# A change to a kernel

A Trainium2 kernel in raw Bass. Each change is traced through the code before it is run; then its result is given, and at the end why.

## The inputs

From the reference program:

~~~python
kernel_name = 'mk_xattn_seq_d4_seqx_r8_5ddc14'
~~~

The reference program's inputs, by name, type and shape:

~~~text
x: float32 [4, 256, 256]
ctx_2048: float32 [4, 256, 256]
mask_BxS2_bf1: bool [4, 256]
mask_BxS2_ik0: int32 [4, 256]
mask_Bx1xSxS2_ff0: float32 [4, 1, 256, 256]
L0_xattn_ln1_scale: float32 [256]
L0_xattn_ln1_offset: float32 [256]
L0_xattn_wq1: float32 [256, 2048]
L0_xattn_bq1: float32 [2048]
L0_xattn_wk1: float32 [256, 2048]
L0_xattn_bk1: float32 [2048]
L0_xattn_wv1: float32 [256, 2048]
L0_xattn_bv1: float32 [2048]
L0_xattn_wo1: float32 [2048, 256]
L0_xattn_bo1: float32 [256]
L0_xattn_bias_k1: float32 [1, 1, 16, 128]
L0_xattn_bias_v1: float32 [1, 1, 16, 128]
L0_xattn_ln2_scale: float32 [256]
L0_xattn_ln2_offset: float32 [256]
L0_xattn_wq2: float32 [256, 2048]
L0_xattn_bq2: float32 [2048]
L0_xattn_wk2: float32 [256, 2048]
L0_xattn_bk2: float32 [2048]
L0_xattn_wv2: float32 [256, 2048]
L0_xattn_bv2: float32 [2048]
L0_xattn_wo2: float32 [2048, 256]
L0_xattn_bo2: float32 [256]
L0_xattn_bias_k2: float32 [1, 1, 16, 128]
L0_xattn_bias_v2: float32 [1, 1, 16, 128]
L0_xattn_ln_mlp_scale: float32 [256]
L0_xattn_ln_mlp_offset: float32 [256]
L0_xattn_w_fc1: float32 [256, 1024]
L0_xattn_b_fc1: float32 [1024]
L0_xattn_w_fc2: float32 [1024, 256]
L0_xattn_b_fc2: float32 [256]
L1_xattn_ln1_w: float32 [256]
L1_xattn_ln1_b: float32 [256]
L1_xattn_q_w: float32 [256, 256]
L1_xattn_q_b: float32 [256]
L1_xattn_k_w: float32 [256, 256]
L1_xattn_k_b: float32 [256]
L1_xattn_v_w: float32 [256, 256]
L1_xattn_v_b: float32 [256]
L1_xattn_cproj_w: float32 [256, 256]
L1_xattn_cproj_b: float32 [256]
L1_xattn_ln2_w: float32 [256]
L1_xattn_ln2_b: float32 [256]
L1_xattn_fc_w: float32 [256, 1024]
L1_xattn_fc_b: float32 [1024]
L1_xattn_proj_w: float32 [1024, 256]
L1_xattn_proj_b: float32 [256]
L2_xattn_q_w: float32 [256, 256]
L2_xattn_q_b: float32 [256]
L2_xattn_kv_w: float32 [256, 512]
L2_xattn_kv_b: float32 [512]
L2_xattn_out_w: float32 [256, 256]
L2_xattn_out_b: float32 [256]
L2_xattn_postnorm_w: float32 [256]
L2_xattn_mlp_w1: float32 [256, 1024]
L2_xattn_mlp_b1: float32 [1024]
L2_xattn_mlp_w2: float32 [1024, 256]
L2_xattn_mlp_b2: float32 [256]
L3_xattn_Wq: float32 [256, 256]
L3_xattn_bq: float32 [256]
L3_xattn_Wk: float32 [256, 64]
L3_xattn_bk: float32 [64]
L3_xattn_Wv: float32 [256, 64]
L3_xattn_bv: float32 [64]
L3_xattn_Wo: float32 [256, 256]
L3_xattn_bo: float32 [256]
L3_xattn_gamma: float32 [256]
L3_xattn_beta: float32 [256]
~~~

## The kernel

This version passes the check below. Parts that the changes do not touch are left out, as marked.

~~~python
from contextlib import ExitStack
import concourse.bass as bass
from concourse import mybir
F32 = mybir.dt.float32
F32R = mybir.dt.float32r
BF16 = mybir.dt.bfloat16
ALU = mybir.AluOpType
ACT = mybir.ActivationFunctionType
AX = mybir.AxisListType
NB = 4
# ... lines 11 to 16 stand in the diff
        self.sems, self.n, self.seen, self.last = {}, {}, {}, {}
        self.id = 0
    def sem(self, role):
# ... lines 20 to 23 left out
    def sig(self, ins, role, by=1):
        s = self.sem(role)
        ins.then_inc(s, by)
        self.n[role] += by
        self.last[role if by == 16 else role.split("_")[0]] = (role, self.n[role])
        return (role, self.n[role])
    def wait(self, eng, *marks):
        for m in marks:
            if m is None:
                continue
            key = (id(eng), m[0])
            if self.seen.get(key, 0) < m[1]:
                eng.wait_ge(self.sems[m[0]], m[1])
                self.seen[key] = m[1]
    def sb(self, stack, name, shape, dt=F32):
        self.id += 1
        return stack.enter_context(self.nc.sbuf_tensor(f"{name}_{self.id}", shape, dt))
def f32(ap):
    return ap.bitcast(F32)
# ... lines 43 to 62 left out
NCOL = _cols()
# ... lines 64 to 71 left out
def program(nc, x_in, ctx_in, mask1, mask2, mask3, wts, cols_in, rows_in, ident_in, out, upto=9):
    with ExitStack() as top:
        k = Ctx(nc, top)
        pe, act, dve, pool, sp = nc.tensor, nc.scalar, nc.vector, nc.gpsimd, nc.sync
        sig, wait = k.sig, k.wait
# ... lines 77 to 81 left out
        CTh = k.sb(top, "CTh", [128, 2, NB * TOK], F32R)
        CTl = k.sb(top, "CTl", [128, 2, NB * TOK], F32R)
        X = k.sb(top, "X", [128, NB * 2, 256])
        ident = k.sb(top, "ident", [128, 128])
        cols = k.sb(top, "cols", [128, NCOL])
        small = k.sb(top, "small", [128, 64])
        neghalf = small[:, 60:62]
        stage = k.sb(top, "stage", [128, 4, 512])
        B = [top.enter_context(nc.psum_tensor(f"bank{i}", [128, 512], F32)) for i in range(8)]
# ... lines 91 to 98 stand in the diff
                          f"ld_x{b}", 16)
        def all_wait(*marks):
            for e in (pe, act, dve, pool, sp):
                wait(e, *marks)
        nh = sig(dve.memset(neghalf, -0.5), "nh")
        chunks = {}
        def make_loader(stage, nst, tag):
            state = {"n": 0, "free": [None] * nst}
            def load(c, j):
                r = state["n"] % nst
                state["n"] += 1
                wait(sp, *(state["free"][r] or ()))
                mark = sig(sp.dma_start(stage[:, r, :], wts[c][:, 512 * j:512 * j + 512]), f"ld_w{tag}{r}", 16)
                return r, mark
            def pieces(c, slot, scale, ncol, free):
                done = chunks[c] = {"marks": []}
                def piece(j, r, mark):
                    src = stage[:, r, :]
                    hi = Wt[slot][:, 512 * j:512 * j + 512]
                    lo = Wt[slot][:, CH + 512 * j:CH + 512 * j + 512]
                    s = scale if j == 0 else 1.0
                    wait(act, mark, *free())
                    if s != 1.0:
                        h = sig(act.activation(hi, src, ACT.Identity, scale=s), "act_whi")
                    else:
                        h = sig(act.copy(hi, src), "act_whi")
                    wait(dve, mark, h)
                    if s != 1.0:
                        l = sig(dve.scalar_tensor_tensor(out=lo, in0=src, scalar=s, in1=f32(hi),
                                                         op0=ALU.mult, op1=ALU.subtract), "dve_wlo")
                    else:
                        l = sig(dve.tensor_tensor(lo, src, f32(hi), ALU.subtract), "dve_wlo")
                    done["marks"] = [h, l]
                    state["free"][r] = (h, l)
                return [(lambda j=j: load(c, j), lambda r, m, j=j: piece(j, r, m)) for j in range(ncol)]
            pieces.state = state
            return pieces
        pieces = make_loader(stage, 4, "a")
        queue, loaded = [], []
        def pop(n):
            for _ in range(n):
                if loaded:
                    mark, split = loaded.pop(0)
                    split(*mark)
            while queue and len(loaded) < 4:
                load, split = queue.pop(0)
                loaded.append((load(), split))
        def boundary():
            all_wait(*k.last.values())
        def ran(work):
            while True:
                try:
                    next(work)
                except StopIteration as end:
                    return end.value
        def advance(works):
            for work in list(works):
                if next(work, "end") == "end":
                    works.remove(work)
        def ln_norm(src, eps, rms, need, scr):
# ... lines 159 to 172 left out
            wait(pool, m, nh)
# ... lines 174 to 186 left out
        def ln_turning(xn_mark, bank, bank_free, dst_h, dst_l, dst_free, s_col, o_col, scr):
            wait(pe, xn_mark, bank_free, ld_id)
# ... lines 189 to 195 left out
            wait(dve, m, ld_cols)
# ... lines 197 to 203 left out
            done = m
# ... lines 205 to 214 left out
        def mm3(o, wh, wl, xh, xl, first, last, skip=False):
# ... lines 216 to 223 left out
        with ExitStack() as st:
# ... lines 225 to 239 left out
            pb = k.sb(st, "pb", [128, 2, 2, 32])
            pbT = k.sb(st, "pbT", [128, 256])
# ... lines 242 to 245 left out
            bqs = k.sb(st, "bqs", [128, 2, 16])
            bo = k.sb(st, "bo", [128, 256])
# ... lines 248 to 275 stand in the diff
                bvf = BVf[:].rearrange("p a b -> p (a b)")[:, 0:400]
                wait(dve, *scr.get("xn_free", ()), *bv_free)
                m = sig(dve.memset(bvf, 0.0), "dve_bv")
                wait(dve, m, ld_cols)
                m = sig(dve.tensor_tensor(bvf[:, 0:18 * 15 + 1:18], col("bias_v", a, 0, 16),
                                          col("bv", a, 0, 16), ALU.subtract), "dve_bv")
                m = sig(dve.tensor_copy(bvf[:, 16:16 + 17 * 15 + 1:17], col("bv", a, 0, 16)), "dve_bv")
                wait(dve, m)
                m = sig(dve.tensor_copy(BVh[:], bvf), "dve_bv")
                wait(dve, m)
                m = sig(dve.tensor_tensor(BVl[:], bvf, f32(BVh[:]), ALU.subtract), "dve_bv")
                scr["xn_free"] = (m,)
                prep["bv", a] = m
            def key_biases(a, bk_free):
                wait(dve, *bk_free)
                if a == 0:
                    m = sig(dve.memset(f32(BK[:]), 0.0), "dve_bk")
                    wait(dve, m)
                m = sig(dve.tensor_copy(BK[:, :, 0, 0], col("bias_k", a, 0, 16)), "dve_bk")
                wait(dve, m)
                prep["bk", a] = sig(dve.tensor_tensor(BK[:, :, 1, 0], col("bias_k", a, 0, 16),
                                                      f32(BK[:, :, 0, 0]), ALU.subtract), "dve_bk")
            def load_bo(a):
                wait(sp, *prep.get("bo_free", ()))
# ... lines 300 to 302 left out
            def g(name, i):
                return T.get((name, i))
            def dec(i):
                return i // 64, (i // 16) % 4, i % 16
            def prelude(a, b):
                n = a * 4 + b
                need = (ld_x[b],) if a == 0 else (x_done[b],)
                m = yield from ln_norm(X[:, 2 * b:2 * b + 2, :], 1e-5, False, need, scr)
                yield
                free = (g("qk", 16 * (n - 2) + 15),) if n >= 2 else ()
                r, marks = yield from ln_turning(m, MISC, T.get("misc_free"), hTh[:, n % 2], hTl[:, n % 2], free,
                                   lambda d: col("ln_s", a, d), lambda d: col("ln_o", a, d), scr)
                T["misc_free"] = r
                T["hT", n] = marks
                wait(pool, m, prep["bo", a])
                m = pool.tensor_tensor(X[:, 2 * b, :], X[:, 2 * b, :], bo[:], ALU.add)
                T["xb", n] = sig(pool.tensor_tensor(X[:, 2 * b + 1, :], X[:, 2 * b + 1, :], bo[:], ALU.add),
                                 "pool_xb")
                prep["bo_free"] = (T["xb", n],)
            def stA(i):
# ... lines 323 to 329 stand in the diff
                    mm3(QKB[:, 0:256], ws, wl, hTh[:, n % 2, d, :], hTl[:, n % 2, d, :], d == 0, d == 1)
                for d in range(2):
                    ws = Wt[p][:, 512 + d * 256 + o:512 + d * 256 + o + 128]
                    wl = Wt[p][:, CH + 512 + d * 256 + o:CH + 512 + d * 256 + o + 128]
                    m = mm3(QKB[:, 256:512], ws, wl, CTh[:, d, b * 256:b * 256 + 256],
                            CTl[:, d, b * 256:b * 256 + 256], d == 0, d == 1)
                T["qk", i] = sig(m, "pe_qk")
            def stA_ev(i):
                a, b, h = dec(i)
                j = i % 2
                wait(act, T["qk", i], g("s", i - 2), bqm)
                qh = sig(act.activation(QTh[:, j, :], QKB[:, 0:256], ACT.Identity, bias=bqs[:, a, h:h + 1]),
                         "act_qk")
                kh = sig(act.activation(KT[:, j, 0, 0:256], QKB[:, 256:512], ACT.Identity,
                                        bias=col("bk", a, h)), "act_qk")
                wait(dve, T["qk", i], g("s", i - 2), kh)
                dve.scalar_tensor_tensor(out=QTl[:, j, :], in0=QKB[:, 0:256], scalar=bqs[:, a, h:h + 1],
                                         in1=f32(QTh[:, j, :]), op0=ALU.add, op1=ALU.subtract)
                T["qk_lo", i] = sig(dve.scalar_tensor_tensor(
                    out=KT[:, j, 1, 0:256], in0=QKB[:, 256:512], scalar=col("bk", a, h),
                    in1=f32(KT[:, j, 0, 0:256]), op0=ALU.add, op1=ALU.subtract), "dve_qk")
            def key_column(i):
                a, b, h = dec(i)
                j = i % 2
                wait(pool, g("s", i - 2), prep["bk", a])
                T["bk", i] = sig(pool.tensor_copy(KT[:, j, :, 256:258], f32(BK[:, h])), "pool_bk")
# ... lines 356 to 361 stand in the diff
                    t0 = b * 256 + t * 128
                    m = mm3(VB[:, t * 256:t * 256 + 256], CTh[:, d, t0:t0 + 128], CTl[:, d, t0:t0 + 128],
                            Wt[p][:, 1024 + d * 256:1280 + d * 256],
                            Wt[p][:, CH + 1024 + d * 256:CH + 1280 + d * 256], d == 0, d == 1)
                if t == 1:
                    m = sig(m, "pe_v")
                    wait(act, m, g("o", i - 4))
                    vh = sig(act.copy(Vh[:, j], VB[:]), "act_v")
                    wait(dve, vh, g("o", i - 4))
                    T["v_lo", i - 1] = T["v_lo", i] = sig(
                        dve.tensor_tensor(Vl[:, j], VB[:].rearrange("p (a b) -> p a b", a=2), f32(Vh[:, j]),
                                          ALU.subtract), "dve_v")
            def stB(i):
                a, b, h = dec(i)
                j = i % 2
                wait(pe, T["qk_lo", i], T["bk", i], g("exp", i - 1))
# ... lines 378 to 395 left out
            def stB2(i):
# ... lines 397 to 400 left out
                wait(pool, T["rl", i], pb1, g("pbT", n - 2))
# ... lines 402 to 406 left out
            def stC(i):
                wait(pe, T["pn", i], g("pt_lo", i - 1), ld_id)
                for t in range(2):
                    for s in range(2):
                        m = pe.transpose(PTB[:, s * 256 + t * 128:s * 256 + t * 128 + 128],
                                         E[:, i % 3, t, s * 128:s * 128 + 128], ident[:])
                T["t", i] = sig(m, "pe_t")
                wait(act, T["t", i], g("o", i - 1))
                m = sig(act.copy(PTh[:], PTB[:]), "act_pt")
                wait(dve, m, g("o", i - 1))
                T["pt_lo", i] = sig(dve.tensor_tensor(PTl[:], PTB[:].rearrange("p (a b) -> p a b", a=2),
                                                      f32(PTh[:]), ALU.subtract), "dve_pt")
            def stD(i):
                a, b, h = dec(i)
                j, o = (i // 2) % 2, (h % 2) * 128
                wait(pe, T["pt_lo", i], T["v_lo", i], g("ot_lo", i - 1))
# ... lines 423 to 427 left out
                m = sig(act.copy(OTh[:], OTB[:, 0:256]), "act_ot")
                wait(dve, m, g("w", i - 1))
                T["ot_lo", i] = sig(dve.tensor_tensor(OTl[:], OTB[:, 0:256], f32(OTh[:]), ALU.subtract),
                                    "dve_ot")
# ... lines 432 to 438 stand in the diff
                for t in range(2):
                    m = mm3(accB[:, t * 256:t * 256 + 256], OTh[:, t * 128:t * 128 + 128],
# ... lines 441 to 443 left out
            def turn_pb(n):
                wait(pe, T["pn", 16 * n + 15], T.get("misc_free"))
                for t in range(2):
                    m = pe.transpose(MISC[0:32, t * 128:t * 128 + 128], pb[:, n % 2, t, :], ident[:])
                T["pbT", n] = m = sig(m, "pe_pbT")
                wait(act, m, g("cc", n - 1), pbz)
                T["misc_free"] = T["pbTs", n] = sig(act.copy(pbT[0:32, :], MISC[0:32, 0:256]),
                                                            "act_pbT")
            def close(n):
                wait(pe, T["pbTs", n], T["cst", n // 4])
                for t in range(2):
                    m = pe.matmul(accB[:, t * 256:t * 256 + 256], pbT[:, t * 128:t * 128 + 128], Cst[:],
                                  start=False, stop=True, skip_group_check=True)
                T["cc", n] = sig(m, "pe_cc")
                b = n % 4
                wait(dve, T["cc", n], T["xb", n])
                T["x", n] = x_done[b] = sig(dve.tensor_tensor(
                    X[:, 2 * b:2 * b + 2, :], accB[:].rearrange("p (a b) -> p a b", a=2),
                    X[:, 2 * b:2 * b + 2, :], ALU.add), "dve_x")
            def value_biases(a):
                wait(pe, prep["bv", a], T.get("misc_free"), *chunks[8 * a + 7]["marks"])
                for h in range(16):
                    o = 1536 + (h % 2) * 256
                    m = mm3(MISC[:, 0:256], BVh[:, 17 * h:17 * h + 128], BVl[:, 17 * h:17 * h + 128],
                            Wt[h // 2][:, o:o + 256], Wt[h // 2][:, CH + o:CH + o + 256], h == 0, h == 15)
# ... lines 469 to 488 stand in the diff
                    queue += pieces(2 + t // 2, 2 + t // 2, SC, 4, lambda: ())
                u = t - 54
                if u >= 0 and u % 2 == 0 and u // 2 < 8:
                    p = u // 2
                    queue += pieces(8 + p, p, SC, 4, lambda p=p: (T["w", 48 + 2 * p + 1],
                                                                      T["bvmm", 0]))
# ... lines 495 to 497 left out
                if u >= 0 and u % 2 == 0 and u // 2 < 6:
                    p = u // 2
                    queue += pieces(16 + p, p, QSCALE.get(16 + p, 1.0), 4,
                                    lambda p=p: (T["w", 112 + 2 * p + 1], T["bvmm", 1]))
                if t < NI:
                    stB(t)
                    pop(1)
# ... lines 505 to 509 left out
                if t < NI:
                    stV(t)
                    stB2(t)
                    pop(1)
# ... lines 514 to 517 left out
                    if (t - 3) % 16 == 15:
                        turn_pb((t - 3) // 16)
                if 3 <= t < NI + 3:
# ... lines 521 to 526 stand in the diff
                advance(preludes)
                if t % 16 == 6 and t // 16 < 7:
                    preludes.append(prelude((t // 16 + 1) // 4, (t // 16 + 1) % 4))
                if t % 64 == 13:
                    value_biases(t // 64)
                if t == 62:
                    key_biases(1, (T["bk", 63],))
            for p in range((NI + 4 - 118 + 1) // 2, 6):
                queue += pieces(16 + p, p, QSCALE.get(16 + p, 1.0), 4, lambda: (T["w", NI - 1],))
            boundary()
        def finish(src, *marks):
            wait(sp, *marks)
            fin = sig(sp.dma_start(out.rearrange("b (t p) d -> p (b t) d", p=128), src), "st", 16)
            wait(sp, fin)
        if upto == 0:
            finish(X[:], *x_done)
            return
        def mlp(m, gelu, wa, wb, row, src, rms, src_done):
            with ExitStack() as st:
# ... lines 546 to 552 left out
                F = B[0:2]
                A2 = [B[2:4], B[4:6]]
                M = [B[6], B[7]]
                T = {}
                b2m = sig(sp.dma_start(b2[:], rows_in[row]), "ld_b2", 16)
                def norm(b):
                    g, o, sc = b // 2, (b % 2) * 256, scr[b % 2]
                    m1 = yield from ln_norm(src[:, 2 * b:2 * b + 2, :], 1e-6 if rms else 1e-5, rms,
                                            (src_done[b],), sc)
                    wait(pool, m1, b2m, x_done[b])
                    for t in range(2):
                        z = sig(pool.tensor_tensor(X[:, 2 * b + t, :], X[:, 2 * b + t, :], b2[:], ALU.add),
# ... lines 565 to 567 left out
                    T["mf", b], T["hT", b] = yield from ln_turning(
                        m1, M[b % 2], T.get(("mf", b - 2)), hTh[:, g, :, o:o + 256],
                        hTl[:, g, :, o:o + 256], (), lambda d: col("m_s", m, d),
                        None if rms else (lambda d: col("m_o", m, d)), sc)
                def fc1(i):
                    g, f = i // 8, i % 8
                    wait(pe, *chunks[16 + wa]["marks"], *T["hT", 2 * g], *T["hT", 2 * g + 1],
                         T.get(("gelu", i - 2)))
                    for d in range(2):
                        o = d * 1024 + f * 128
                        z = mm3(F[i % 2][:], Wt[wa][:, o:o + 128], Wt[wa][:, CH + o:CH + o + 128],
                                hTh[:, g, d, :], hTl[:, g, d, :], d == 0, d == 1)
                    z = sig(z, "pe_f1")
                    wait(act, z, T.get(("gl", i - 2)))
                    T["gelu", i] = z = sig(act.activation(G[:, i % 2, :], F[i % 2][:], gelu,
                                                          bias=col("m_b1", m, f)), "act_gelu")
                    wait(dve, z, T.get(("f2", i - 2)))
                    z = sig(dve.tensor_copy(GH[:, i % 2, :], G[:, i % 2, :]), "dve_gh")
                    wait(dve, z)
                    T["gl", i] = sig(dve.tensor_tensor(GL[:, i % 2, :], G[:, i % 2, :],
                                                       f32(GH[:, i % 2, :]), ALU.subtract), "dve_gl")
                def fc2(i):
                    g, f = i // 8, i % 8
                    wait(pe, T["gl", i], *chunks[16 + wb]["marks"])
                    for t in range(4):
                        z = mm3(A2[g][t // 2][:, (t % 2) * 256:(t % 2) * 256 + 256],
                                GH[:, i % 2, t * 128:t * 128 + 128], GL[:, i % 2, t * 128:t * 128 + 128],
                                Wt[wb][:, f * 256:f * 256 + 256], Wt[wb][:, CH + f * 256:CH + f * 256 + 256],
                                f == 0 and t % 2 == 0, f == 7, skip=True)
                    T["f2", i] = sig(z, "pe_f2")
                    if f == 7:
                        for b in (2 * g, 2 * g + 1):
                            wait(dve, T["f2", i], T["xb", b])
                            x_done[b] = sig(dve.tensor_tensor(
                                X[:, 2 * b:2 * b + 2, :], A2[g][b % 2][:].rearrange("p (a b) -> p a b", a=2),
                                X[:, 2 * b:2 * b + 2, :], ALU.add), "dve_x")
                first = [norm(0), norm(1)]
                while first:
                    advance(first)
                pop(4)
                ahead = [norm(2)]
                for i in range(17):
                    if i == 1:
                        ahead.append(norm(3))
                    advance(ahead)
                    if i < 16:
                        fc1(i)
                    pop(1)
# ... lines 616 to 625 left out
        def heads(l, sl, mask_in):
            nh, d, nkv = {1: (16, 16, 16), 2: (16, 16, 16), 3: (32, 8, 8)}[l]
# ... lines 628 to 633 left out
            rep_h = nh // nkv
# ... lines 635 to 638 left out
            Y = X
            with ExitStack() as st:
# ... lines 641 to 643 left out
                Q = k.sb(st, "Q", [128, 2, nh, 256], BF16)
# ... lines 645 to 648 left out
                qF = k.sb(st, "qF", [128, 2, 256])
                kF = k.sb(st, "kF", [128, 2, 256])
# ... lines 651 to 657 stand in the diff
                OS = k.sb(st, "OS", [128, 2, nh // 4, 256])
                On = k.sb(st, "On", [128, 2, 256])
                rl = k.sb(st, "rl", [128, 2, nh])
# ... lines 661 to 666 left out
                SB, PTB, OB, PB, MB = B[0:2], B[2:4], B[4], B[5:7], B[7]
                T = {}
                ldv = sig(sp.dma_start(vb[:], rows_in[ROWS[f"vb{l}"]]), "ld_vb", 16)
                ldo = sig(sp.dma_start(ob[:], rows_in[ROWS[f"ob{l}"]]), "ld_ob", 16)
                if l == 3:
# ... lines 672 to 677 left out
                    ldg = sig(sp.dma_start(gam[:], rows_in[ROWS["gamma"]]), "ld_g", 16)
                    ldb = sig(sp.dma_start(bet[:], rows_in[ROWS["beta"]]), "ld_b", 16)
# ... lines 680 to 693 left out
                def parts(ps_mark, srcs, P_, Fr, tag, dst, sel, role, dst_free):
# ... lines 695 to 703 left out
                    F_, P = Fr[0:rows, 0:no, :], [P_[0:rows, q, 0:no] for q in range(3)]
                    free = T.get("dma" + tag, ((), (), ()))
                    made = [[], [], []]
                    def spread(part, ready):
                        wait(sp, ready, dst_free)
# ... lines 709 to 712 left out
                    wait(act, z, *free[0])
# ... lines 714 to 718 left out
                    wait(act, z, *free[1])
                    z = sig(act.copy(P[1], F_), "act_m" + tag)
                    spread(1, z)
                    wait(pool, z, *free[2])
# ... lines 723 to 726 left out
                def prep_turn(b):
                    free = T.get(("hfree", b - 1))
                    bank = PB[1]
                    if l == 1:
# ... lines 731 to 733 left out
                        T["pbq"], T["hT", b] = yield from ln_turning(T["xn", b], bank, T.get("pbq"), hTh[:], hTl[:], (free,),
                                                       lambda i: col("l_s", 1, i), lambda i: col("l_o", 1, i), scr)
                    else:
                        wait(pe, x_done[b], T.get("pbq"), ld_id)
                        for e in range(2):
                            for t in range(2):
                                z = pe.transpose(bank[:, e * 256 + t * 128:e * 256 + t * 128 + 128],
                                                 X[:, 2 * b + t, e * 128:e * 128 + 128], ident[:])
                        rd = z = sig(z, "pe_xT")
                        yield
                        wait(act, z, free)
                        h = sig(act.copy(hTh[:], bank[:]), "act_hhi")
                        yield
                        wait(dve, h, free)
                        lo = sig(dve.tensor_tensor(hTl[:], bank[:].rearrange("p (a b) -> p a b", a=2), f32(hTh[:]),
                                                   ALU.subtract), "dve_hlo")
                        T["pbq"] = lo
                        T["hT", b] = (h, lo)
                    wait(pool, rd, ldo, x_done[b])
                    for t in range(2):
                        z = sig(pool.tensor_tensor(Y[:, 2 * b + t, :], X[:, 2 * b + t, :], ob[:], ALU.add), "pool_xb")
                    T["xb", b] = z
                    yield
                def prep_q(b):
                    j = b % 2
                    ps = PB[1]
                    wait(pe, *T["hT", b], *chunks[c]["marks"], T.get("pbq"))
                    for m in range(2):
                        for e in range(2):
                            o = e * 256 + m * 128
                            z = mm3(ps[:, m * 256:m * 256 + 256], w[:, o:o + 128], w[:, CH + o:CH + o + 128],
                                    hTh[:, e, :], hTl[:, e, :], e == 0, e == 1)
                    z = T["hfree", b] = sig(z, "pe_q")
                    yield
                    T["Q", b] = yield from parts((z, qbm), [(m, 128, ps[:, m * 256:m * 256 + 256], qbs[:, m:m + 1], None)
                                                for m in range(2)], qP, qF, "q",
                                     lambda n: Q[n * d:n * d + d, j, :, :], qp, "dq", T.get(("S", b - 2)))
                    yield
                def prep_mask(b):
                    j = b % 2
                    if l == 3:
                        wait(sp, T.get(("mx", (b - 1) * nh - 1, 1)))
                        T["mask", b] = sig(sp.dma_start(M3[:, j], mask_in[b].rearrange("(t p) s -> p t s", p=128)),
                                           f"ld_m{j}", 16)
                        return
                    wait(sp, T.get(("mrep", b - 2)))
                    z = sig(sp.dma_start(mraw[:, j, :], mask_in[b]), f"ld_m{j}", 16)
# ... lines 781 to 787 left out
                    z = sig(dve.tensor_scalar(mrow[:, j, 0:256], mrep[:, j, :], 1.0, -BIG, ALU.subtract, ALU.mult),
                            "dve_mk")
                    wait(sp, z, T.get(("S", b - 2)))
                    T["mdma", b] = sig(sp.dma_start(K[96:97, j, :, :], mrow[0:nkv, j, :]), f"dm{j}", 16)
                def prep_k(b, half):
                    j = b % 2
                    rh, rl_ = ((CTh[:, :, b * 256:b * 256 + 256], CTl[:, :, b * 256:b * 256 + 256]) if half == 0
                               else (hTh[:], hTl[:]))
                    tag = "kq"[half]
                    ps = PB[half]
                    wait(pe, *chunks[c]["marks"], T.get("pb" + tag))
                    if half:
                        wait(pe, *T["hT", b])
                    for m in range(nm_t):
                        for e in range(2):
                            o = 512 + e * 256 + m * 128 if l != 3 else 1024 + e * 64
# ... lines 804 to 806 left out
                    if half:
# ... lines 808 to 810 left out
                    mul = mrep[:, j, :] if l != 3 and half == 0 else None
                    srcs = [(m, rows, ps[0:rows, m * 256:m * 256 + 256], col("kb", l, m)[0:rows], mul)
                            for m in range(nm_t)]
                    P_, Fr = (kP, kF) if half == 0 else (qP, qF)
                    T["K", b, half] = yield from parts((z, T["mrep", b]) if mul is not None else (z,), srcs, P_, Fr, tag,
                                     lambda n: K[n * d:n * d + d, j, :, half * 256:half * 256 + 256],
                                     kp, f"dk{half}", T.get(("S", b - 2)))
                    if half == 0:
                        T["kmul", b] = T["F" + tag]
                    yield
                def prep_v(b, half):
                    j = b % 2
                    lh, ll, t0 = (CTh, CTl, b * 256) if half == 0 else (hTh, hTl, 0)
                    tag = "kq"[half]
                    ps = PB[half]
                    wd = nkv * d
                    wait(pe, *chunks[c]["marks"], T.get("pb" + tag))
                    for t in range(2):
                        for e in range(2):
                            o = 1024 + e * 256 if l != 3 else 1152 + e * 64
                            s = slice(t0 + t * 128, t0 + t * 128 + 128)
                            z = mm3(ps[:, t * 256:t * 256 + wd], lh[:, e, s], ll[:, e, s], w[:, o:o + wd],
                                    w[:, CH + o:CH + o + wd], e == 0, e == 1)
                    z = sig(z, "pe_v" + tag)
                    if half:
# ... lines 836 to 838 left out
                    for t in range(2):
                        z = sig(dve.tensor_tensor(
                            V[:, j, 2 * half + t, :, 0:d],
                            ps[:, t * 256:t * 256 + wd].rearrange("p (h d) -> p h d", d=d),
                            vb[:, 0:wd].rearrange("p (h d) -> p h d", d=d), ALU.add), "dve_v")
                    T["pb" + tag] = z
                    T["V", b, half] = z
                def scores(b, h):
                    i, j = b * nh + h, b % 2
                    wait(pe, *T["Q", b], *T["K", b, 0], *ones)
                    if l != 3:
                        wait(pe, T["mdma", b])
                    if l == 2:
                        wait(pe, *T["K", b, 1])
                    for t in range(2):
                        if l == 2:
                            ps, o = SB[t], 0
                            wait(pe, T.get(("ex", i - 1, t)))
                        else:
                            ps, o = SB[i % 2], t * 256
                            wait(pe, T.get(("ex", i - 2, 1)), T.get(("mx", i - 2, 1)))
                        z = pe.matmul(ps[:, o:o + NK], Q[0:R, j, h, t * 128:t * 128 + 128], K[0:R, j, h // rep_h, :],
                                      start=True, stop=True)
                        if l == 2:
                            T["s", i, t] = sig(z, "pe_s")
                    if l != 2:
                        T["s", i, 0] = T["s", i, 1] = sig(z, "pe_s")
                    T["S", b] = T["s", i, 1]
                    r = i % 4
                    if l == 1:
                        wait(dve, T["s", i, 1], T.get(("ex", i - 4, 1)))
                        z = sig(dve.tensor_reduce(nm[:, r, :], SB[i % 2][:].rearrange("p (a b) -> p a b", a=2),
                                                  AX.X, ALU.max, negate=True), "dve_mx")
                        T["mx", i, 0] = T["mx", i, 1] = z
                    for t in range(2):
                        if l == 2:
                            wait(dve, T["s", i, t], T.get(("ex", i - 4, 1)))
                            T["mx", i, t] = sig(dve.tensor_reduce(nm[:, r, t:t + 1], SB[t][:], AX.X, ALU.max,
                                                                  negate=True), "dve_mx")
                        if l == 3:
                            wait(dve, T["s", i, 1], T["mask", b], T.get(("ex", i - 3, 1)))
                            T["mx", i, t] = sig(dve.tensor_tensor_reduce(
                                out=Em[:, i % 3, t, :], in0=SB[i % 2][:, t * 256:t * 256 + 256], in1=M3[:, j, t, :],
                                scale=-1.0, scalar=3.4e38, op0=ALU.add, op1=ALU.min,
                                accum_out=nm[:, r, t:t + 1]), "dve_mx")
                def exps(b, h):
                    i = b * nh + h
                    r = i % 4
                    for t in range(2):
                        wait(act, T["mx", i, t], T.get(("T", i - LAG - 1)))
                        if l == 3:
                            src = Em[:, i % 3, t, :]
                        elif l == 2:
                            src = SB[t][:]
                        else:
                            src = SB[i % 2][:, t * 256:t * 256 + 256]
                        T["ex", i, t] = sig(act.activation(E[:, i % (LAG + 1), t, :], src, ACT.Exp, bias=nm[:, r, t:t + 1],
                                                           scale=-1.0 if l == 3 else 1.0), "act_ex")
                def turn(b, h):
                    i = b * nh + h
                    wait(pe, T["ex", i, 1])
                    for u in range(nkt // 2):
                        n = i * (nkt // 2) + u
                        bank = PTB[n % 2]
                        wait(pe, T.get(("ev", n - 2)))
                        for t in range(2):
                            for s in range(2):
                                o = (2 * u + s) * 128
                                z = pe.transpose(bank[:, s * 256 + t * 128:s * 256 + t * 128 + 128],
                                                 E[:, i % (LAG + 1), t, o:o + 128], ident[:])
                        z = sig(z, "pe_T")
                        dst = PT[:, i % NPT, 2 * u:2 * u + 2, :]
                        src = bank[:].rearrange("p (a b) -> p a b", a=2)
                        if n % 2:
                            wait(act, z, T.get(("pv", (i - NPT) // 4)))
                            T["ev", n] = sig(act.copy(dst, src), "act_ev")
                        else:
                            wait(dve, z, T.get(("pv", (i - NPT) // 4)))
                            T["ev", n] = sig(dve.tensor_copy(dst, src), "dve_ev")
                    T["T", i] = z
                def pv(b, g):
                    i0, j = b * nh + 4 * g, b % 2
                    gi = i0 // 4
                    e0 = (i0 + 4) * (nkt // 2)
                    wait(pe, T["V", b, 0], T.get(("V", b, 1)), *[T["ev", n] for n in range(i0 * (nkt // 2), e0)], T.get(("os", gi - 1)))
                    for s in range(nkt):
                        for q in range(4):
                            z = pe.matmul(OB[32 * q:32 * q + 32, 0:256], V[:, j, s, (4 * g + q) // rep_h, :],
                                          PT[:, (i0 + q) % NPT, s, :], start=s == 0, stop=s == nkt - 1,
                                          skip_group_check=True)
                    z = T["pv", gi] = T["PV", b] = sig(z, "pe_pv")
                    wait(act, z, T.get(("post", b - 2)))
                    T["os", gi] = T["OS", b] = sig(act.copy(OS[:, j, g, :], OB[:, 0:256]), "act_os")
# ... lines 932 to 981 left out
                def last_norm(b):
# ... lines 983 to 992 left out
                    wait(sp, z)
                    T["sto", b] = sig(sp.dma_start(out[b].rearrange("(t p) d -> p t d", p=128), Yo[:, j]),
# ... lines 995 to 1005 left out
                preps = [prep_mask(0), from_queries(0), from_ctx(0)]
                while preps:
                    advance(preps)
                posts = []
                N = NB * nh
                for i in range(N + LAG + 2):
                    b, h = i // nh, i % nh
                    if h == 0 and b + 1 < NB:
# ... lines 1014 to 1034 stand in the diff
                    advance(posts)
                pop(12)
                if l == 3:
                    wait(sp, *[T["sto", b] for b in range(NB)])
# ... lines 1039 to 1043 left out
        if upto == 2:
            finish(X[:], *x_done)
            return
        mlp(1, ACT.Gelu_apprx_tanh, 3, 4, ROWS["b2_1"], X, False, x_done)
        if upto == 3:
            finish(X[:], *x_done)
# ... lines 1050 to 1053 left out
        queue += pieces(22, 6, 1.0, 4, lambda: ())
# ... lines 1055 to 1063 left out
def layouts(i):
    import numpy as np
    A = {n: np.asarray(v) for n, v in i.items()}
    def dt(w):
        return w.reshape(2, 128, -1).transpose(1, 0, 2)
    chunks = []
# ... lines 1070 to 1084 left out
    chunks.append(np.concatenate([dt(w).reshape(128, 512) for w in (
        dh(A["L1_xattn_q_w"], 16, 128), dh(A["L1_xattn_k_w"], 16, 128), A["L1_xattn_v_w"],
        A["L1_xattn_cproj_w"])], 1))
    chunks += mlp(A["L1_xattn_fc_w"], A["L1_xattn_proj_w"])
    kv = A["L2_xattn_kv_w"]
    chunks.append(np.concatenate([dt(w).reshape(128, 512) for w in (
        dh(A["L2_xattn_q_w"], 16, 128), dh(kv[:, 0::2], 16, 128), kv[:, 1::2], A["L2_xattn_out_w"])], 1))
# ... lines 1092 to 1113 left out
    cols = np.ascontiguousarray(np.concatenate(cs, 1))
# ... lines 1115 to 1121 left out
    m1 = np.ascontiguousarray(np.broadcast_to(A["mask_BxS2_bf1"].view(np.uint8)[:, None, :], (4, 128, 256)))
# ... lines 1123 to 1128 left out
def kernel(**inputs):
# ... lines 1130 to 1134 left out
    for name, a in layouts(inputs).items():
        arrays[f"in_{name}"] = a
        args.append(nc.dram_tensor(f"in_{name}", a.shape, mybir.dt.from_np(a.dtype), kind="ExternalInput").ap())
# ... lines 1138 to 1141 left out
~~~

## The check

Each version is built for the chip and then run in the instruction-level simulator with its race detector on. The run must end, and the outputs must be finite and agree with the reference within bounds. A version can fail by a data race, a semaphore race, a deadlock, NaN or inf, wrong values, a read of memory that it has not written, or a refusal by the build. The simulator fills memory that was never written with NaN and refuses most reads of bytes that still belong to an earlier tile.

## Change 1, to the kernel above

~~~diff
--- before.py
+++ after.py
@@ -11,6 +11,9 @@
 TOK = 256
 CH = 2048
 NSLOT = 8
+ORDER = {1: "TSXPAB", 2: "TSXPAB", 3: "TSXPAB"}
+XL = {1: 0, 2: 0, 3: 0}
+LAGS = {1: 3, 2: 2, 3: 3}
 class Ctx:
     def __init__(self, nc, stack):
         self.nc, self.stack = nc, stack
@@ -91,8 +94,6 @@
         def col(name, i, j=0, n=1):
             at = COLS[name, i][0] + j
             return cols[:, at:at + n]
-        ld_id = sig(sp.dma_start(ident[:], ident_in), "ld_id", 16)
-        ld_cols = sig(sp.dma_start(cols[:], cols_in), "ld_cols", 16)
         ld_x = [None] * NB
         def load_x(b):
             ld_x[b] = sig(sp.dma_start(X[:, 2 * b:2 * b + 2, :], x_in[b].rearrange("(t p) d -> p t d", p=128)),
@@ -248,28 +249,39 @@
             scr = ln_scratch(st)
             SC = 1.0 / float(128.0 ** 0.5)
             accB, S0, S1, QKB, VB, PTB, OTB, MISC = B
-            ldc, ct = [], []
-            for r in range(4):
-                ldc.append(sig(sp.dma_start(stage[:, r, :], ctx_in[128 * (r // 2):128 * (r // 2) + 128,
-                                                                   512 * (r % 2):512 * (r % 2) + 512]),
-                               f"ld_c{r}", 16))
+            def inits():
+                z1 = sig(pool.memset(pb[:], 0.0), "pool_ini")
+                wait(pool, z1)
+                m1 = sig(pool.memset(pb[:, :, :, 16:17], 1.0), "pool_ini")
+                wait(pool, m1)
+                return m1, sig(pool.memset(pbT[:], 0.0), "pool_ini")
+            ct = [[], []]
+            def ctx_pieces(half):
+                cc = slice(512 * half, 512 * half + 512)
+                def load(d):
+                    state = pieces.state
+                    r = state["n"] % 4
+                    state["n"] += 1
+                    wait(sp, *(state["free"][r] or ()))
+                    return r, sig(sp.dma_start(stage[:, r, :], ctx_in[128 * d:128 * d + 128, cc]), f"ld_wa{r}", 16)
+                def split(d, r, mark):
+                    wait(act, mark)
+                    h = sig(act.copy(CTh[:, d, cc], stage[:, r, :]), "act_ct")
+                    wait(dve, mark, h)
+                    lo = sig(dve.tensor_tensor(CTl[:, d, cc], stage[:, r, :], f32(CTh[:, d, cc]), ALU.subtract),
+                             "dve_ct")
+                    ct[half] += [h, lo]
+                    pieces.state["free"][r] = (h, lo)
+                return [(lambda d=d: load(d), lambda r, m, d=d: split(d, r, m)) for d in range(2)]
             load_x(0)
-            for r in range(4):
-                cc = slice(512 * (r % 2), 512 * (r % 2) + 512)
-                wait(act, ldc[r])
-                h = sig(act.copy(CTh[:, r // 2, cc], stage[:, r, :]), "act_ct")
-                wait(dve, ldc[r], h)
-                l = sig(dve.tensor_tensor(CTl[:, r // 2, cc], stage[:, r, :], f32(CTh[:, r // 2, cc]),
-                                          ALU.subtract), "dve_ct")
-                ct += [h, l]
-                pieces.state["free"][r] = (h, l)
-            wait(dve, ld_cols)
-            z1 = sig(dve.memset(pb[:], 0.0), "dve_ini")
-            wait(dve, z1)
-            pb1 = sig(dve.memset(pb[:, :, :, 16:17], 1.0), "dve_ini")
-            pbz = sig(dve.memset(pbT[:], 0.0), "dve_ini")
-            for a in range(2):
-                bqm = sig(dve.tensor_scalar(bqs[:, a, :], col("bq", a, 0, 16), SC, None, ALU.mult), "dve_ini")
+            ld_id = sig(sp.dma_start(ident[:], ident_in), "ld_id", 16)
+            ld_cols = sig(sp.dma_start(cols[:], cols_in), "ld_cols", 16)
+            queue += ctx_pieces(0)
+            queue += pieces(0, 0, SC, 4, lambda: ())
+            queue[5:5] = ctx_pieces(1)
+            queue += pieces(1, 1, SC, 4, lambda: ())
+            pop(0)
+            pb1, pbz = inits()
             BVf = scr["xn"]
             prep = {}
             def consts(a, bv_free):
@@ -323,7 +335,7 @@
                 a, b, h = dec(i)
                 c, p, o = 8 * a + h // 2, h // 2, (h % 2) * 128
                 n, j = 4 * a + b, i % 2
-                wait(pe, *chunks[c]["marks"], *T["hT", n], *ct, g("qk_lo", i - 1))
+                wait(pe, *chunks[c]["marks"], *T["hT", n], *ct[b // 2], g("qk_lo", i - 1))
                 for d in range(2):
                     ws = Wt[p][:, d * 256 + o:d * 256 + o + 128]
                     wl = Wt[p][:, CH + d * 256 + o:CH + d * 256 + o + 128]
@@ -356,6 +368,7 @@
             def stV(i):
                 a, b, h = dec(i)
                 p, j, t = h // 2, (i // 2) % 2, i % 2
+                wait(pe, *chunks[8 * a + p]["marks"])
                 if t == 0:
                     wait(pe, g("v_lo", i - 2))
                 for d in range(2):
@@ -432,7 +445,7 @@
             def stE(i):
                 a, b, h = dec(i)
                 n, p = i // 16, h // 2
-                wait(pe, T["ot_lo", i])
+                wait(pe, T["ot_lo", i], *chunks[8 * a + p]["marks"])
                 if h == 0:
                     wait(pe, g("x", n - 1))
                 o = 1536 + (h % 2) * 256
@@ -469,20 +482,27 @@
                 T["bvmm", a] = m = sig(m, "pe_cst")
                 wait(act, m, g("cc", 4 * a - 1))
                 T["misc_free"] = T["cst", a] = sig(act.copy(Cst[:], MISC[:, 0:256]), "act_cst")
-            consts(0, ())
-            key_biases(0, ())
             load_bo(0)
-            queue += pieces(0, 0, SC, 4, lambda: ())
-            pop(0)
-            ran(prelude(0, 0))
-            queue += pieces(1, 1, SC, 4, lambda: ())
             for b in range(1, NB):
                 load_x(b)
-            pop(4)
-            pop(2)
+            first = prelude(0, 0)
+            next(first)
+            pop(1)
+            next(first)
+            pop(1)
+            wait(dve, ld_cols)
+            for a in range(2):
+                bqm = sig(dve.tensor_scalar(bqs[:, a, :], col("bq", a, 0, 16), SC, None, ALU.mult), "dve_ini")
+            next(first)
+            pop(1)
+            next(first)
+            pop(1)
+            ran(first)
+            key_biases(0, ())
             stA(0)
             stA_ev(0)
             key_column(0)
+            pop(1)
             preludes = []
             for t in range(NI + 4):
                 if t < 12 and t % 2 == 0:
@@ -521,6 +541,8 @@
                     stD(t - 3)
                 if 2 <= t < NI + 2:
                     stC(t - 2)
+                if t == 1:
+                    consts(0, ())
                 if t == 50:
                     consts(1, (T["bvmm", 0],))
                     load_bo(1)
@@ -651,7 +673,7 @@
                 NPT = 5 if l == 2 else 6
                 hTh = k.sb(st, "hTh", [128, 2, 256], F32R)
                 hTl = k.sb(st, "hTl", [128, 2, 256], F32R)
-                LAG = 2 if l == 2 else 3
+                LAG = LAGS[l]
                 E = k.sb(st, "E", [128, LAG + 1, 2, NK])
                 PT = k.sb(st, "PT", [128, NPT, nkt, 256])
                 nm = k.sb(st, "nm", [128, 4, 2])
@@ -1014,21 +1036,24 @@
                         while preps:
                             advance(preps)
                         preps = [prep_mask(b + 1), from_queries(b + 1), from_ctx(b + 1)]
-                    if 0 <= i - LAG < N:
-                        turn((i - LAG) // nh, (i - LAG) % nh)
-                    if i < N:
-                        scores(b, h)
-                        exps(b, h)
-                    v = i - LAG - 1
-                    if 0 <= v < N and v % 4 == 3:
-                        pv(v // nh, (v % nh) // 4)
+                    for op in ORDER[l]:
+                        if op == "T" and 0 <= i - LAG < N:
+                            turn((i - LAG) // nh, (i - LAG) % nh)
+                        if op == "S" and i < N:
+                            scores(b, h)
+                        if op == "X" and XL[l] <= i < N + XL[l]:
+                            exps((i - XL[l]) // nh, (i - XL[l]) % nh)
+                        v = i - LAG - 1
+                        if op == "P" and 0 <= v < N and v % 4 == 3:
+                            pv(v // nh, (v % nh) // 4)
+                        if op == "A":
+                            advance(preps)
+                        if op == "B" and not (v >= 0 and v % nh == nh - 1):
+                            advance(posts)
                     if v >= 0 and v % nh == nh - 1:
                         while posts:
                             advance(posts)
                         posts.append(post(v // nh))
-                    else:
-                        advance(posts)
-                    advance(preps)
                     if h % 2 == 0:
                         pop(1)
                 while posts:
~~~

### Trace

1. Hunks in order.
 - Constants `ORDER`, `XL`, `LAGS`.
 - `ld_id`, `ld_cols` move from the top to after `load_x(0)`.
 - The context load and split becomes `ctx_pieces`, with `stage` slots shared with the weights, semaphores `ld_wa{r}`, and `ct` split in two halves. The `pb`/`pbT` memsets move to Pool under `pool_ini`. The queue is built as ctx half 0, chunk 0, ctx half 1 inserted at index 5, chunk 1.
 - `stA` waits on `ct[b // 2]`; `stV` and `stE` gain `chunks[...]["marks"]` waits.
 - The start sequence changes: `prelude(0, 0)` is stepped with `pop(1)` between, `bqs` is made there, `key_biases(0)` comes later, and `pop(4)`, `pop(2)` go.
 - `consts(0, ())` moves to t == 1.
 - `LAG = LAGS[l]`, and the heads loop runs over `ORDER[l]`.

2. Moved loads. `ld_id` and `ld_cols` are bound before `prelude(0, 0)` is stepped, and `ln_turning` looks them up in the enclosing scope when called. The new `bqs` lines have `wait(dve, ld_cols)` directly in front. `key_biases(0)` reads `col("bias_k", ...)` later on the same DVE queue, so that wait covers it. ACT reads `col("bk", a, h)` after waiting on `bqm`, which follows `ld_cols`. These hold.

3. Stage slots and `ld_wa{r}`. Could two DMAs share one semaphore in flight? `load` takes `r = state["n"] % 4` and waits on `state["free"][r]`. `pop` loads only `while queue and len(loaded) < 4`, so load n+4 is traced after split n, which sets `free[r]` to the ACT and DVE readers of that slot. The readers themselves waited on the earlier mark. One DMA at a time per slot semaphore; the reuse is ordered.

4. Pool memsets. `wait(pool, z1)` orders the ones after the zeros. `stB2` waits on `pb1` and `turn_pb` has `wait(act, m, g("cc", n - 1), pbz)`. SBUF memset is legal on Pool. Nothing is lost from the removed DVE block except `bqm`, which is recreated before `stA_ev(0)`.

5. Queue contents, run by hand. `ctx_pieces(0)` gives 2 entries and chunk 0 gives 4, six in all; `queue[5:5]` inserts two before the last of chunk 0. With chunk 1 the split order is: 1 c0d0, 2 c0d1, 3 w0j0, 4 w0j1, 5 w0j2, 6 c1d0, 7 c1d1, 8 w0j3, 9 w1j0, 10 w1j1, 11 w1j2, 12 w1j3. `pop(0)` loads 1 to 4 and splits none.

6. First trip. Four `pop(1)` calls run before `stA(0)`, making splits 1 to 4. `stA` reads `Wt[p]` columns 0 to 511 (j=0, queries) and 512 to 1023 (j=1, keys). At `stA(0)`, `chunks[0]["marks"]` holds the marks of w0j1, later on the same ACT and DVE queues than w0j0; `ct[0]` holds all four marks. Good. The fifth pop splits w0j2, needed by `stV(0)` at columns 1024 to 1535. Good.

7. Does head 2 get chunk 1 in time? `done["marks"]` is a Python list read when `stA` is traced: a piece not yet split puts nothing in it. `stA(2)` has `c = 8*0 + 2//2 = 1`, `p = 1`. The printed loop pops are one after `stB(t)` and one after `stB2(t)`. t=0 gives splits 6 and 7; t=1 gives 8 and 9. `stB(2)` needs `T["qk_lo", 2]` by direct indexing, so `stA(2)` and `stA_ev(2)` are traced before `stB(2)` at t=2, which comes before that trip's first pop. At most splits 1 to 9 exist by then. Split 10, w1j1, the key weights of chunk 1, does not.

8. Does another line fill the gap? The exact call of `stA(t + 1)` and lines 505 to 509 and 514 to 517 are left out; the printed pops are the ones counted. The before version had `pop(4)` and `pop(2)`, six weight pieces split before the loop, so w1j3 was split by the end of t=0. The new version enters with three weight pieces split and two context pieces still ahead of w0j3, a deficit of five pieces. The added waits in `stV` and `stE` cannot help: they too copy whatever marks exist when traced.

9. Is it a race or a read too early? The split of w1j1 is traced after `stB(2)`. On ACT its `act.copy(hi, src)` stands behind the `stA_ev(2)` activations, which follow `wait(act, T["qk", i], ...)`. `T["qk", 2]` is signalled by the last matmul of `stA(2)`. The Trainium skill gives ScalarE a strict FIFO queue. So the high half is written after the matmul that reads it, and the low half is written by DVE after `wait(dve, mark, h)`. Read and write are therefore ordered, in the wrong direction: PE reads `Wt[1]` columns 512 to 767 and their low copies before anything has written them. Those bytes hold the NaN fill, and the product goes to `QKB[:, 256:512]`.

10. Does the gap close later? `stA(4)` needs chunk 2 before `stB(4)`: t=0 to 3 give eight pops, 13 splits in all, so only w2j0. The rate of four pops per two trips equals the queue growth in `if t < 12 and t % 2 == 0`, so each later chunk to 7 has the same lack. `stV(2)`, after the first pop of t=2, sees split 10 and reads w1j2, which is split 11; the same fault.

11. `consts(0, ())` at t=1. It writes `BVf`, which is `scr["xn"]`. The first prelude is finished by `ran(first)` and the next is appended at t=6. `wait(dve, *scr.get("xn_free", ()), ...)` is the same guard as at t=50, though what sets `xn_free` in `ln_turning` is left out. `prep["bv", 0]` is first read by `value_biases(0)` at t=13, after it was set.

12. Heads loop. `"TSXPAB"` with `XL` zero traces turn, scores, exps, pv as before; `LAGS` repeats the old values 3, 2, 3. Only `advance(preps)` moves ahead of the posts. Dependencies are stored marks, with `v` set on every inner pass. No evident fault here.

13. Weighing. The certain item on the printed pops is that chunk 1's key weights are read before they are written, at head 2, very early in the run. It is a consequence of trace order, not of timing. The first symptom is expected to be a read of never-written SBUF; NaN in the scores is the alternative face of the same fault. The remaining doubt is a pop in an unseen line.

Verdict before the run: it reads memory that it has not written, or goes out of bounds (chance of passing: 24 in 100).

### Result

The version read memory that it had not written, or went out of bounds.

~~~text
RuntimeError: Attempt to read data for sbuf tensor W1x_13 (id: 18) accessed memory that's uninitialized
~~~

## Trying a fix

Steps 7 to 10 found this fault. `W1x_13` is likely weight slot 1, that is `Wt[1]`, read for chunk 1 unsplit. Ten splits are owed before the loop, five are traced. One `pop` splits only what is loaded, at most four, so the missing five need two calls.

~~~diff
--- before.py
+++ after.py
@@ -503,5 +503,6 @@
             stA_ev(0)
             key_column(0)
-            pop(1)
+            pop(4)
+            pop(2)
             preludes = []
             for t in range(NI + 4):
~~~

Four early splits plus six make ten: four context pieces, all of chunk 0, and `w1j0` and `w1j1`. That is the weight lead the passing version had, with two pieces loaded, so later chunks should keep pace too. The added pieces wait on nothing later, since `free` is empty and slot reuse follows earlier splits. The remaining risk is a hidden fault in `consts(0, ())` at t == 1 or in the reordered `advance(preps)`, both resting partly on left-out lines. Chance of passing: 80 in 100.

The patched version passed the check.

The pass bears out the trace-order cause; the patched version was not run on a chip. The patch cures the fault by tracing five more splits before the loop.

"Ten splits are owed before the loop" is false on the likely place of `stA(2)` in trip 1: `pop(4)` alone makes eight, and trip 0 splits `w1j0` and `w1j1`.

`ctx_pieces(1)`, first needed at head 32, could be queued after chunk 7, but that alone would not do: by the printed pops `value_biases(0)` would need 34 splits and 33 would precede it.

## Why change 1 failed

The rule lies in the code: `stA` can be ordered only behind splits already traced when it is traced, since `done["marks"]` is a Python list read at that moment. Before the change, `pop(4)` and `pop(2)` split six weight pieces ahead of the loop, and the context splits stood outside the queue.

A chip would be harmed (not run): the copy stands behind `stA_ev(2)`, so the matmul reads old bytes.

The trace in hindsight. Step 7 decided it and holds on recount, as do the thirteen splits of step 10 and the deficit of five in step 8.

Step 9 is false in "columns 512 to 767": with o = 0 and two values of d, `stA(2)` reads 512 to 639 and 768 to 895.

Step 11 missed that `value_biases(0)` at t == 13 reads w7j3, split 36, after 33 printed splits. The patched version has room for 38 there, so all 36 pieces are split. The `stV(2)` and `stA(4)` faults of step 10 are absent too: by the printed pops, 15 splits precede `stV(2)`, which needs the eleventh, and at least 16 precede `stA(4)` if it is traced in trip 3, which needs the fourteenth.

The result settles step 13's doubt about an unseen pop: none closed the gap. The pop count and the exact place of `stA(2)` rested on left-out lines; that it is traced before `stB(2)` follows from the printed `T["qk_lo", i]`.

To carry over. When a change reorders a work queue that is emptied by counted pops, or cuts the pops before the loop, count the splits traced before each consumer: a wait on a list of marks cannot cover a piece that is split later.
